# A change to a kernel

A Trainium2 kernel in Tile. Each change is traced through the code before it is run; then its result is given, and at the end why.

## The inputs

From the reference program:

~~~python
kernel_name = 'mk_gnn_ffn_d1_gnn_r8_6ff0ff'
~~~

The reference program's inputs, by name, type and shape:

~~~text
x: float32 [6250, 512]
src: int32 [100000]
dst: int32 [100000]
edge_attr_8: float32 [100000, 8]
L0_gnn_W: float32 [512, 512]
L0_gnn_b: float32 [512]
L0_gnn_w_att_src: float32 [8, 64]
L0_gnn_w_att_dst: float32 [8, 64]
L0_ffn_Wa: float32 [3, 160, 160]
L0_ffn_ba: float32 [3, 160]
L0_ffn_Ws: float32 [3, 160, 160]
L0_ffn_bs: float32 [3, 160]
~~~

## The kernel

This version passes the check below. Parts that the changes do not touch are left out, as marked.

~~~python
import math
from types import SimpleNamespace
import numpy as np
import concourse.bass as bass
import concourse.tile as tile
from concourse import mybir
from concourse.bass import ds
F32 = mybir.dt.float32
F32R = mybir.dt.float32r
BF16 = mybir.dt.bfloat16
I32 = mybir.dt.int32
AF = mybir.ActivationFunctionType
ALU = mybir.AluOpType
AX = mybir.AxisListType
SP_ONLY = [mybir.EngineType.SP]
IN_RANGE = "edge endpoints are node numbers"
P = 128
D = 512
HEADS = 8
HD = 64
HW_ = HD + 1
ROW = HEADS * HW_
CPW = 3
WE = CPW * P
SPAN = 64
RING = 48
EPS = 1e-5
FAR = 99999
NEG = -1.0e30
MAGIC = 12582912.0
RANGE = 80.0
RB = 7
EARLY = (4,7)
PB = 4
MARGIN = 1.6
ACT_HEADS = 2
GBUFS = 7
AB = 8
LATE = 5
TAIL = (2, 2)
NEAR = 0.1
YIELD = 0.5
SEM = 0.15
DMA = (0.7, 1.2)
LAG = (0, 0, 10, 12, 18)
RW = 2
SPLIT = ((0, 0), (0, 1), (0, 2), (1, 0), (1, 1), (2, 0))
NF = 6 * len(SPLIT)
FREE = ()
class Plan:
    def __init__(self, n, e):
        self.N, self.E = n, e
        self.NT = NT = -(-n // P)
        self.NP = NT * P
        self.NCH = -(-e // P)
        self.NW = -(-self.NCH // CPW)
        self.W0 = -(-self.NW // 2)
        self.NG = self.W0
        self.count = [self.W0, self.NW - self.W0]
        self.TB = TB = min(int(min(n, n * (self.W0 * WE / e) ** 2)) // P, NT - 1)
        self.span = [[], []]
        for g in range(self.NG):
            for k in range(2):
                i = self.window(g, k)
                if i is None:
                    self.span[k].append(SPAN)
                else:
                    rows = n * (min((i + 1) * WE, e) ** 2 - (i * WE) ** 2) / e**2
                    self.span[k].append(min(math.ceil(rows + 2 * math.sqrt(rows + 1)) + 2, SPAN))
        self.first = [np.cumsum([0] + [r - 1 for r in rows]) for rows in self.span]
        self.covers = self.first[0][-1] >= (TB + 1) * P and self.first[1][-1] >= (NT - TB) * P
        def group_of(t, s):
            w = math.sqrt(min((t + 1 - s) * P, n) / n) * e / WE
            g = math.ceil(w + MARGIN) if s == 0 else self.NW - 1 - math.floor(w - MARGIN)
            return min(max(int(g), 0), self.NG - 1)
        self.ready = {}
        for t in range(NT):
            self.ready[t] = self.NG - 1 if t == TB else group_of(t, 0 if t < TB else 1)
        order = sorted(range(NT), key=lambda t: (self.ready[t], t == TB, t))
        sizes, k = [], NT
        for c in TAIL if NT > 2 * PB else []:
            sizes.insert(0, c)
            k -= c
        while k > 0:
            sizes.insert(0, min(PB, k))
            k -= PB
        self.batches, i = [], 0
        for c in sizes:
            self.batches.append(order[i : i + c])
            i += c
    def window(self, g, s):
        return (g if s == 0 else self.NW - 1 - g) if 0 <= g < self.count[s] else None
    def late(self, b):
        return min(self.ready[t] for t in self.batches[b]) >= self.NG - LATE and len(self.batches[b]) <= CPW
    def ring_windows(self, g):
        age = [(g - k // 2) % (P // 2) for k in range(P)]
        return [self.window(g - a, k % 2) if a < RING else None for k, a in enumerate(age)]
def host_arrays(plan, x, src, dst, attr, W, b, wsrc, wdst, Wa, ba, Ws, bs):
    c = np.ascontiguousarray
    f = np.float32
    N, E, NT, NP, NCH, NW = plan.N, plan.E, plan.NT, plan.NP, plan.NCH, plan.NW
    A = {}
    xp = np.zeros((NP, D), f)
    xp[:N] = x
    A["x"] = xp
    xq = xp.reshape(P, NT, 4, P)
    A["xT"] = c(xq.transpose(1, 3, 2, 0)).reshape(NT, P, 4 * P)
    ep = NCH * P
    sp = np.zeros(ep, np.int32)
    sp[:E] = src
    dp = np.full(ep, FAR, np.int32)
    dp[:E] = dst
# ... lines 113 to 117 left out
    for g in range(plan.NG):
        for k in range(2):
            w = plan.window(g, k)
            for q in range(CPW):
                cho.append(w * CPW + q if w is not None and w * CPW + q < NCH else -1)
    cho = np.array(cho)
    good = cho >= 0
    NC = len(cho)
    def chunks(a, fill):
        o = np.full((NC,) + a.shape[1:], fill, a.dtype)
        o[good] = a[cho[good]]
        return o
# ... lines 130 to 141 left out
    LW = plan.LW = 4 * -(-(2 * plan.NG) // 4)
# ... lines 143 to 163 left out
    for t in range(NT):
# ... lines 165 to 168 left out
        for s in (0, 1) if t == plan.TB else (0,) if t < plan.TB else (1,):
            for gw, side in ((g + 1, s == 0), (g - RING, s == 1)):
                w = plan.window(gw, s)
                if w is not None and side:
                    above.append((anchor[w], (t + 1) * P))
                elif w is not None:
                    below.append((anchor[w], t * P))
    A["lo_q"] = lq
    nr = max(len(above), len(below))
    ready = np.zeros((1, 2, nr), np.int32)
    need = np.zeros((1, 2, nr), f)
# ... lines 180 to 198 left out
    for k, (Wt, bt) in enumerate(((Wa, ba), (Ws, bs))):
        l1[:, k * P : (k + 1) * P] = Wt[1][:P, :P].T
        l1[:, 2 * P + 32 * k : 2 * P + 32 * (k + 1)] = Wt[1][P:, :P].T
        for p in range(2):
            q = 2 * k + p
            for col, row in ((0, feat_rows[p][0]), (1, feat_rows[p][1]), (35, 4), (36, 5)):
                for r in range(row, 6 * len(SPLIT), 6):
                    l0[r, q * P : (q + 1) * P] = Wt[0][:P, col]
                    l0[r, 4 * P + 32 * q : 4 * P + 32 * (q + 1)] = Wt[0][P:, col]
# ... lines 208 to 219 left out
    K = np.zeros((P, 478), f)
# ... lines 221 to 225 left out
    K[:, 257:321] = np.tile(16 - np.arange(16), 4)
# ... lines 227 to 229 left out
    for c, (_, w) in enumerate(SPLIT):
        K[6 * c : 6 * c + 6, 473 + w] = 1
    for r in range(RB):
        K[[3 * r, 3 * r + 2], 476] = 1
        K[3 * r + 1, 477] = 1
    A["const"] = K
    return A
def bc(ap, shape):
    return ap.to_broadcast(shape)
def rsqrt_steps(nc, pool, v, n, out):
    i = pool.tile([P, n], I32, name="rs_i")
    t = pool.tile([P, n], F32, name="rs_t")
# ... lines 242 to 254 left out
def run_all(steps):
    for _ in steps:
        pass
class Thread:
    def __init__(self, rank, begin, make, end, order):
        self.rank, self.begin, self.make, self.end, self.order = rank, begin, make, end, order
        self.steps = None
class Scheduler:
    def __init__(self):
        self.free = dict.fromkeys("VPASG", 0.0)
        self.done = {}
        self.threads = []
        self.queue = 0.0
    def add(self, rank, begin, make, end=None, order=()):
        self.threads.append(Thread(rank, begin, make, end, order))
    def advance(self, th):
        try:
            s = next(th.steps)
        except StopIteration:
            self.threads.remove(th)
            if th.end is not None:
                self.done[th.end] = th.last
            return
        th.engine, th.cost = s[0], s[1]
        th.after = s[2] if len(s) > 2 else (None,)
        th.name = s[3] if len(s) > 3 else None
        th.delay = s[4] if len(s) > 4 else SEM
    def ready(self, th):
        t = th.t0
        for a in th.after:
            d = th.own if a is None or isinstance(a, str) else self.done
            if a not in d:
                return None
            t = max(t, d[a])
        return t
    def run(self):
        while self.threads:
            for th in list(self.threads):
                if th.steps is None and all(b in self.done for b in th.begin + th.order):
# ... lines 294 to 298 left out
            for e in "GVPAS":
                c = [(max(self.free[e], r), th) for th in self.threads if th.steps is not None and th.engine == e
                     for r in (self.ready(th),) if r is not None]
                if not c:
                    continue
                first = min(t for t, _ in c)
                t, th = min((x for x in c if x[0] <= first + NEAR), key=lambda x: (x[1].rank, x[0]))
                t, th = min((x for x in c if x[0] <= t + YIELD * th.cost), key=lambda x: (x[1].rank, x[0]))
                if best is None or t < best[0]:
                    best = (t, th)
# ... lines 309 to 323 left out
class Banks:
    def __init__(self, pool, n, sched=None):
        self.pool, self.n, self.sched = pool, n, sched
        self.taken, self.number, self.read = 0, {}, {}
        self.update()
    def update(self):
        if self.sched is not None:
            t = 0.0
            for m in (1, 2):
                k = self.taken - self.n + m - 1
                t = None if t is None else max(t, self.read[k]) if k in self.read else t if k < 0 else None
                if t is None:
                    self.sched.done.pop(("bank", m), None)
                else:
                    self.sched.done[("bank", m)] = t
    def take(self):
        t = self.pool.tile([P, D], F32, name="bank")
        self.number[id(t)] = (self.taken, t)
        self.taken += 1
        self.update()
        return t
    def free(self, t):
        k, _ = self.number.pop(id(t))
        if self.sched is not None:
            self.read[k] = self.sched.now + SEM
            self.update()
def program(tc, plan, x, xT, src_l, dst_l, dnx_l, attr_l, src_e, dst_e, attr_e, anchor, low, high,
            cov, lo_q, ready, need, W, vec, l0, l1, l2, fb0, fb1, fb2, const, out):
    nc = tc.nc
    N, NT, NP, NCH, NG = plan.N, plan.NT, plan.NP, plan.NCH, plan.NG
    NC, LW, TB = 2 * CPW * NG, plan.LW, plan.TB
    PSUM = bass.MemoryType.PSUM
    dram = tc.alloc_tile_pool(name="dram", bufs=1, space=bass.MemoryType.DRAM)
    cp = tc.alloc_tile_pool(name="cp", bufs=1)
    T = dram.tile([NP, ROW], F32, name="T")
    EDM = dram.tile([2 * NP + 2 * SPAN, 48], BF16, name="EDM")
    AGG = [dram.tile([NP + P, ROW], F32, name="AGG0"), dram.tile([NP + P, ROW], F32, name="AGG1")]
    ks = cp.tile([P, 478], F32, name="ks")
    iota = ks[:, 0:128]
    cmap = ks[:, 128:256].rearrange("p (w j) -> p w j", w=2)
    pmod = ks[:, 256:257]
    c16 = ks[:, 257:321]
    i16 = ks[:, 321:337]
    ident = ks[:, 337:465]
    pick = ks[:, 465:473]
    part = ks[:, 473:476]
    halves = ks[:, 476:478]
    src_sb = cp.tile([P, NC], I32, name="src_sb")
    lreg = cp.tile([1, LW], I32, name="lreg")
    dloc = cp.tile([P, NC], F32, name="dloc")
    dlb = cp.tile([P, NC], BF16, name="dlb")
    loq = cp.tile([P, NT], F32, name="loq")
    narrow = cp.tile([P, 1], F32, name="narrow")
    idb = cp.tile([P, P], BF16, name="idb")
    bad = cp.tile([1, 8], F32, name="bad")
    ones = cp.tile([P, P], F32, name="ones")
    mxb = cp.tile([P, 16], F32, name="mxb")
    ES = cp.tile([P, NT, HEADS], F32, name="ES")
    EV = cp.tile([P, NT, 16], F32, name="EV")
    E3 = cp.tile([P, NT, 3, 16], BF16, name="E3")
    w0 = cp.tile([NF, 5 * P], BF16, name="w0")
    w1 = cp.tile([P, 2 * P + 64 + 5 * P], F32, name="w1")
    w2 = cp.tile([P, 2 * P], F32, name="w2")
    q0 = cp.tile([P, 5], F32, name="q0")
    q1 = cp.tile([P, 5], F32, name="q1")
    q2 = cp.tile([P, 1], F32, name="q2")
    with tc.tile_pool(name="n1", bufs=1) as n1, tc.tile_pool(name="n2", bufs=2) as n2, \
            tc.tile_pool(name="n3", bufs=3) as n3, tc.tile_pool(name="n4", bufs=4) as n4, \
            tc.tile_pool(name="np", bufs=5, space=PSUM) as npp, \
            tc.tile_pool(name="nq", bufs=1, space=PSUM) as nq, tc.manual_schedule():
        xv = x.rearrange("(p t) d -> p t d", t=NT)
        Tv = T.rearrange("(p t) d -> p t d", t=NT)
        LEAD = RB + 3
        xr, xt, xs, pt, tr, s3s = {}, {}, {}, {}, {}, {}
        nm = n1.tile([P, NT], F32, name="nm")
        ssq = n1.tile([P, NT], F32, name="ssq")
        var = n1.tile([P, NT], F32, name="var")
        rstd = n1.tile([P, NT], F32, name="rstd")
        waste = n1.tile([P, D], F32, name="waste")
        starts = [0, EARLY[0]]
        while starts[-1] < NT:
            starts.append(starts[-1] + (RB if len(starts) > 2 else EARLY[1]))
        late = sum(EARLY)
        def load_x(t):
            if t < NT:
                xr[t] = n4.tile([P, D], F32, name="xr")
                nc.sync.dma_start(xr[t], xv[:, t, :])
        def load_xT(t):
            if t < NT:
                xt[t] = n4.tile([P, D], F32, name="xt")
                nc.sync.dma_start(xt[t], xT[t])
        def stats(t):
            if t < NT:
                nc.scalar.activation(waste, xr[t], AF.Copy, scale=-1.0 / D, accum_out=nm[:, t : t + 1])
                nc.scalar.activation(waste, xr[t], AF.Square, bias=nm[:, t : t + 1], accum_out=ssq[:, t : t + 1])
        def upper(t, e):
            if t < NT:
                xs[t] = [n3.tile([P, D], F32R, name=f"x{k}") for k in range(2)]
                if e is nc.scalar:
                    e.activation(xs[t][0], xt[t], AF.Copy)
                else:
                    e.tensor_copy(xs[t][0], xt[t])
        def lower(t):
            if t < NT:
                e = nc.gpsimd if t >= late and t % 4 == 1 else nc.vector
                e.tensor_tensor(out=xs[t][1], in0=xt[t], in1=xs[t][0], op=ALU.subtract)
        def deviations(t0):
            n = min(NT, starts[starts.index(t0) + 1]) - t0
            c = slice(t0, t0 + n)
            yield
            nc.vector.tensor_scalar(var[:, c], ssq[:, c], 1.0 / D, EPS, op0=ALU.mult, op1=ALU.add)
            yield from rsqrt_steps(nc, n2, var[:, c], n, rstd[:, c])
            if t0 < late:
                return
            sg = n2.tile([P, RB], F32, name="sg")
            s1 = n2.tile([P, RB], F32R, name="s1")
            s3 = n2.tile([P, RB, 3], F32, name="s3")
            yield
            nc.vector.tensor_tensor(out=sg[:, :n], in0=var[:, c], in1=rstd[:, c], op=ALU.mult)
            yield
            nc.vector.tensor_copy(s1[:, :n], sg[:, :n])
            yield
            nc.vector.tensor_copy(s3[:, :n, 0:2], bc(s1[:, :n, None], [P, n, 2]))
            yield
            nc.vector.tensor_tensor(out=s3[:, :n, 2:3], in0=sg[:, :n, None], in1=s1[:, :n, None], op=ALU.subtract)
            s3s[t0] = s3[:, :n, :].rearrange("p t k -> p (t k)")
        nc.vector.memset(ones, 1.0)
        nc.scalar.activation(waste[:, 0:1], ones[:, 0:1], AF.Copy)
        wts = []
        for oc in range(4):
            wts.append(n1.tile([P, D], F32, name=f"wt{oc}"))
            nc.sync.dma_start(wts[oc], W[oc * P : (oc + 1) * P, :])
            if oc == 1:
                nc.sync.dma_start(ks, const)
        vb = n1.tile([P, 3 * D], F32, name="vb")
        for t in range(4):
            load_xT(t)
            load_x(t)
            if t == 1:
                nc.sync.dma_start(vb, vec.to_broadcast([P, 3 * D]))
        nc.vector.memset(bad, 0.0)
        sT = [n1.tile([P // 2, P], F32, name=f"sT{k}") for k in range(2)]
        for a in sT:
            nc.vector.memset(a, 0.0)
        sT = [a.bitcast(F32R) for a in sT]
        zr = n1.tile([P, ROW], F32, name="zr")
        nc.gpsimd.memset(zr, 0.0)
        z = n1.tile([P, 48], BF16, name="z")
        nc.gpsimd.memset(z, 0.0)
        bT = n1.tile([P // 2, RB, D], F32, name="bT")
        nc.gpsimd.memset(bT, 0.0)
        WT = [n1.tile([P, 4, D], F32R, name=f"WT{k}") for k in range(2)]
        ms = n1.tile([P, 4], F32, name="ms")
        def center(oc):
            nc.scalar.activation(waste, wts[oc], AF.Copy, scale=-1.0 / D, accum_out=ms[:, oc : oc + 1])
            nc.vector.tensor_scalar(wts[oc], wts[oc], ms[:, oc : oc + 1], None, op0=ALU.add)
        def turn(oc):
            p_ = npp.tile([P, D], F32, name="pt")
            for kc in range(4):
                nc.tensor.transpose(p_[:, kc * P : (kc + 1) * P], wts[oc][:, kc * P : (kc + 1) * P], ident)
            pv_ = p_.rearrange("p (k o) -> p k o", k=4)
            o = [w[:, :, oc * P : (oc + 1) * P] for w in WT]
            nc.scalar.activation(o[0], pv_, AF.Copy)
            nc.vector.tensor_tensor(out=o[1], in0=pv_, in1=o[0], op=ALU.subtract)
        center(0)
        for oc in range(4):
            if oc < 3:
                center(oc + 1)
            turn(oc)
        for t in range(2):
            upper(t, nc.vector)
            lower(t)
        nc.vector.tensor_copy(idb, ident)
        h = P // 2
        b0 = n1.tile([h, D], F32R, name="b0")
        b1 = n1.tile([h, D], F32, name="b1")
        def bias_steps():
            yield
            nc.vector.tensor_copy(b0, vb[:h, 0:D])
            yield
            nc.vector.tensor_tensor(out=b1, in0=vb[:h, 0:D], in1=b0, op=ALU.subtract)
            yield
            nc.vector.tensor_scalar(b1, b1, halves[:h, 1:2], None, op0=ALU.mult)
            yield
            nc.vector.scalar_tensor_tensor(b1, b0, halves[:h, 0:1], b1, op0=ALU.mult, op1=ALU.add)
        for t in range(EARLY[0]):
            stats(t)
            load_x(t + 4)
        for _ in deviations(0):
            pass
        loi = n1.tile([1, LW], I32, name="loi")
        lon = n1.tile([1, LW], I32, name="lon")
        low_ = n1.tile([1, LW], I32, name="low")
        cvi = n1.tile([1, 2, LW], I32, name="cvi")
        ti = n1.tile([P, NC], I32, name="ti")
        tj = n1.tile([P, NC], I32, name="tj")
        lob = n1.tile([P, LW], I32, name="lob")
        lqi = n1.tile([P, NT], I32, name="lqi")
        nr = ready.shape[1] // 2
        rd = n1.tile([1, 2, nr], I32, name="rd")
        nd = n1.tile([1, 2, nr], F32, name="nd")
        v = n1.tile([P, NC], F32, name="v")
        vs = n1.tile([P, 1], F32, name="vs")
        sp = n1.tile([1, LW], F32, name="sp")
        df = n1.tile([1, 2, nr], F32, name="df")
        bx = n1.tile([1, 2], F32, name="bx")
        cf = n1.tile([1, LW], F32, name="cf")
        w0f = n1.tile([NF, 5 * P], F32, name="w0f")
        w0p = n1.tile([NF, 5 * P], BF16, name="w0p")
        w0s = n1.tile([NF, 5 * P], F32, name="w0s")
        aux = [(bT[3 * r : 3 * r + 3, r, :], b1[3 * r : 3 * r + 3, :]) for r in range(RB)]
        bT = bT.bitcast(F32R)
        aux += [
            (loi, anchor), (lon, high), (low_, low), (cvi, cov.rearrange("a (k n) -> a k n", k=2)), (rd, ready.rearrange("a (k n) -> a k n", k=2)),
            (nd, need.rearrange("a (k n) -> a k n", k=2)), (ti, dst_l), (tj, dnx_l), (lob, anchor.to_broadcast([P, LW])),
            (lqi, lo_q), (src_sb, src_l),
            (w0f, l0[:NF]), (w1, l1), (w2, l2), (q0, fb0), (q1, fb1), (q2, fb2), (EDM[0:SPAN, :], z[:SPAN, :]), (EDM[SPAN + NP : 2 * SPAN + NP, :], z[:SPAN, :]),
        ]
        for k, rows in ((0, range(0, TB * P + 1, P)), (1, range(SPAN, SPAN + (NT - TB) * P, P))):
            for r in rows if not plan.covers else sorted({rows[0], rows[-1]}):
                aux.append((AGG[k][r : r + P, :], zr))
        def index_steps():
            yield
            nc.vector.tensor_tensor(out=sp, in0=lon, in1=low_, op=ALU.subtract)
            nc.vector.tensor_tensor(out=sp, in0=sp, in1=cvi[:, 1, :], op=ALU.is_gt)
            yield
            nc.vector.tensor_reduce(out=bad[:, 1:2], in_=sp, axis=AX.X, op=ALU.add)
            nc.vector.tensor_tensor(out=df[:, 0, :], in0=rd[:, 0, :], in1=nd[:, 0, :], op=ALU.is_lt)
            nc.vector.tensor_tensor(out=df[:, 1, :], in0=rd[:, 1, :], in1=nd[:, 1, :], op=ALU.is_ge)
            yield
            nc.vector.tensor_reduce(out=bad[:, 2:3], in_=df.rearrange("p k n -> p (k n)"), axis=AX.X, op=ALU.add)
            yield
            nc.vector.tensor_tensor(out=v, in0=tj, in1=ti, op=ALU.is_lt)
            yield
            nc.vector.tensor_reduce(out=vs, in_=v, axis=AX.X, op=ALU.add)
            yield
            yield
            pv = nq.tile([P, D], F32, name="pv")
            nc.tensor.matmul(pv[0:1, 0:1], vs, ones[:, 0:1], start=True, stop=True)
            yield
            nc.vector.tensor_copy(bad[:, 0:1], pv[0:1, 0:1])
            nc.vector.tensor_tensor(
                out=dloc.rearrange("p (w c) -> p w c", c=CPW), in0=ti.rearrange("p (w c) -> p w c", c=CPW),
                in1=bc(lob[:, : 2 * NG, None], [P, 2 * NG, CPW]), op=ALU.subtract)
            yield
            nc.vector.tensor_reduce(out=bx[:, 0:1], in_=bad[:, 0:3], axis=AX.X, op=ALU.add)
            nc.vector.tensor_scalar(bx[:, 1:2], bx[:, 0:1], 1.0, None, op0=ALU.min)
            yield
            yield
            nc.tensor.matmul(pv[:, 1:2], ones[0:1, :], bx[:, 1:2], start=True, stop=True)
            yield
            nc.vector.tensor_scalar(narrow, pv[:, 1:2], -1.0, 1.0, op0=ALU.mult, op1=ALU.add)
            nc.vector.tensor_copy(dlb, dloc)
            nc.vector.tensor_copy(loq, lqi)
            yield
            lv, lrv = (a.rearrange("p (g k) -> p g k", k=2) for a in (loi, sp))
            nc.vector.tensor_scalar(lrv[:, :, 0:1], lv[:, :, 0:1], (TB + 1) * P - 1, None, op0=ALU.min)
            nc.vector.tensor_scalar(lrv[:, :, 1:2], lv[:, :, 1:2], TB * P, 0, op0=ALU.subtract, op1=ALU.max)
            yield
            nc.vector.tensor_tensor(out=cf, in0=cvi[:, 0, :], in1=sp, op=ALU.subtract)
            yield
            nc.vector.scalar_tensor_tensor(lreg, cf, bx[:, 1:2], sp, op0=ALU.mult, op1=ALU.add)
            for k in range(3):
                yield
                nc.vector.tensor_copy(w0p, w0f)
                if k < 2:
                    nc.vector.tensor_tensor(out=w0f, in0=w0f, in1=w0p, op=ALU.subtract)
                yield
                if k == 0:
                    nc.vector.tensor_scalar(w0s, w0p, part[:NF, 0:1], None, op0=ALU.mult)
                else:
                    nc.vector.scalar_tensor_tensor(w0s, w0p, part[:NF, k : k + 1], w0s, op0=ALU.mult, op1=ALU.add)
            yield
            nc.vector.tensor_copy(w0, w0s)
        work = index_steps()
        chain = bias_steps()
        m01, seen, nxt = {}, EARLY[0] - 1, EARLY[0]
        for t in range(NT + 3):
            if t >= 2:
                for _ in range(2):
                    if aux:
                        o, i_ = aux.pop(0)
                        nc.sync.dma_start(o, i_)
            t0 = max(a for a in starts if a <= t)
            if t < NT:
                pt[t] = npp.tile([P, D], F32, name="pt")
                steps = [(xs[t][a][:, kc * P : (kc + 1) * P], WT[b][:, kc, :]) for kc in range(4) for a, b in ((0, 0), (0, 1), (1, 0))]
                if t >= late:
                    steps.append((sT[starts.index(t0) % 2], bT[:, t - t0, :]))
                for i, (l, r) in enumerate(steps):
                    nc.tensor.matmul(pt[t], l, r, start=(i == 0), stop=(i == len(steps) - 1))
            if t + 1 in s3s:
                s3 = s3s.pop(t + 1)
                ps = nq.tile([P, D], F32, name="pq")
                nc.tensor.transpose(ps[: s3.shape[1], :P], s3, ident)
            load_xT(t + 4)
            k = t - 1
            if 0 <= k < NT:
                u = n2.tile([P, D], F32, name="u")
                uv = u.rearrange("p (h d) -> p h d", h=HEADS)
                tr[k] = n4.tile([P, HEADS, HW_], F32, name="tr")
                if k < late:
                    nc.vector.scalar_tensor_tensor(u, pt[k], rstd[:, k : k + 1], vb[:, 0:D], op0=ALU.mult, op1=ALU.add)
                else:
                    nc.scalar.activation(u, pt[k], AF.Copy, scale=rstd[:, k : k + 1])
                nc.vector.scalar_tensor_tensor(tr[k][:, :, 0:HD], uv, 0.2, uv, op0=ALU.mult, op1=ALU.max)
            upper(t + 2, nc.scalar)
            next(chain, None)
            lower(t + 2)
            while seen < min(t + LEAD, 2 * t + EARLY[0] + 1, NT + RB):
                seen += 1
                stats(seen)
                load_x(seen + 4)
            if t == 1:
                run_all(chain)
            if nxt < NT and seen + 1 >= starts[starts.index(nxt) + 1]:
                run_all(chain)
                chain = deviations(nxt)
                nxt = starts[starts.index(nxt) + 1]
            j = t - 2
            red = [(tr[j][:, :, HD], m01[j][0]), (EV[:, j, 0:HEADS], m01[j][1])] if 0 <= j < NT else []
            if red:
                next(chain, None)
                nc.vector.tensor_reduce(out=red[0][0], in_=red[0][1], axis=AX.X, op=ALU.add)
                next(chain, None)
            if 0 <= k < NT:
                m01[k] = []
                for q in range(2):
                    m = n2.tile([P, HEADS, HD], F32, name=f"m{q}")
                    wv = vb[:, (q + 1) * D : (q + 2) * D].rearrange("p (h d) -> p h d", h=HEADS)
                    (nc.gpsimd if k < NT - 1 else nc.vector).tensor_tensor(out=m, in0=tr[k][:, :, 0:HD], in1=wv, op=ALU.mult)
                    m01[k].append(m)
            if red:
                nc.sync.dma_start(Tv[:, j, :], tr[j].rearrange("p h d -> p (h d)"))
                nc.vector.tensor_reduce(out=red[1][0], in_=red[1][1], axis=AX.X, op=ALU.add)
                next(chain, None)
            if 0 <= t - 3 < NT:
                nc.scalar.activation(ES[:, t - 3, :, None], tr[t - 3][:, :, HD : HW_], AF.Copy)
            if t >= 8 and (t % 2 == 0 or t > 30):
                next(work, None)
            next(chain, None)
            if t + 1 in starts[2:] and t + 1 < NT:
                nc.vector.tensor_copy(sT[starts.index(t + 1) % 2][: s3.shape[1], :], ps[: s3.shape[1], :P])
            if t + (1 if t < EARLY[0] else 2) in starts:
                run_all(chain)
        for o, i_ in aux:
            nc.sync.dma_start(o, i_)
        run_all(work)
        mm = n1.tile([P, 16], F32, name="mm")
        esv = ES.rearrange("p t h -> p h t")
        nc.vector.tensor_reduce(out=mm[:, 0:8], in_=esv, axis=AX.X, op=ALU.max)
        nc.vector.tensor_reduce(out=mm[:, 8:16], in_=esv, axis=AX.X, op=ALU.min)
        nc.vector.tensor_scalar(mm[:, 8:16], mm[:, 8:16], -1.0, None, op0=ALU.mult)
        pm = nq.tile([P, D], F32, name="pq")
        nc.tensor.transpose(pm[:16, :P], mm, ident)
        mc = n1.tile([16, 1], F32, name="mc")
        nc.vector.tensor_reduce(out=mc, in_=pm[:16, :P], axis=AX.X, op=ALU.max)
        mcb = n1.tile([16, P], F32, name="mcb")
        nc.vector.tensor_scalar(mcb, ones[:16, :], mc, None, op0=ALU.mult)
        pb = nq.tile([P, D], F32, name="pq")
        nc.tensor.matmul(pb[:, 0:16], mcb, ident[:16, :16], start=True, stop=True)
        nc.vector.tensor_copy(mxb, pb[:, 0:16])
    nc.vector.tensor_tensor(out=EV[:, :, 8:16], in0=EV[:, :, 0:8], in1=bc(mxb[:, None, 0:8], [P, NT, 8]), op=ALU.add)
    nc.vector.scalar_tensor_tensor(EV[:, :, 8:16], EV[:, :, 8:16], 0.2, EV[:, :, 8:16], op0=ALU.mult, op1=ALU.max)
    for k in range(3):
        nc.vector.tensor_copy(E3[:, :, k, :], EV)
        if k < 2:
            nc.vector.tensor_tensor(out=EV, in0=EV, in1=E3[:, :, k, :], op=ALU.subtract)
    nc.sync.dma_start(EDM[SPAN : SPAN + NP, :].rearrange("(p t) c -> p t c", t=NT), E3.rearrange("p t k c -> p t (k c)"))
    sr = cp.tile([1, 8], F32, name="sr")
    nc.vector.tensor_tensor(out=sr, in0=mxb[0:1, 0:8], in1=mxb[0:1, 8:16], op=ALU.add)
    nc.vector.tensor_scalar(sr, sr, RANGE, None, op0=ALU.is_le)
    nc.vector.tensor_scalar(sr, sr, -1.0, 1.0, op0=ALU.mult, op1=ALU.add)
    nc.vector.tensor_reduce(out=bad[:, 3:4], in_=sr, axis=AX.X, op=ALU.add)
    def residual(ag, xs, rs, nm, ssq):
        agv = ag.rearrange("p (h d) -> p h d", h=HEADS)
        yield "V", 0.07
        nc.vector.tensor_scalar(rs, agv[:, :, HD], 1e-37, None, op0=ALU.max)
        yield "V", 0.12
        nc.vector.reciprocal(rs, rs)
        yield "V", 0.6
        nc.vector.tensor_tensor(out=agv[:, :, 0:HD], in0=agv[:, :, 0:HD], in1=bc(rs[:, :, None], [P, HEADS, HD]), op=ALU.mult)
        yield "V", 0.6
        xv_ = xs.rearrange("p (h d) -> p h d", h=HEADS)
        nc.vector.tensor_tensor(out=xv_, in0=xv_, in1=agv[:, :, 0:HD], op=ALU.add)
        yield "A", 0.61
        nc.scalar.activation(ag[:, 0:D], xs, AF.Copy, scale=-1.0 / D, accum_out=nm)
        yield "A", 0.71
        nc.scalar.activation(ag[:, 0:D], xs, AF.Square, bias=nm, accum_out=ssq)
    def features(nt, p1, p2, banks, xs, nm, ssq, F, got):
        X2 = p1.tile([P, nt, 112], F32, name="X2")
        var = p1.tile([P, nt], F32, name="var2")
        rstd = p1.tile([P, nt], F32, name="rstd2")
        nmr = p2.tile([P, nt], F32, name="nmr")
        sc = p2.tile([P, nt], F32, name="sc")
        yield "V", 0.07
        nc.vector.tensor_scalar(var, ssq, 1.0 / D, EPS, op0=ALU.mult, op1=ALU.add)
        yield from rsqrt_steps(nc, p1, var, nt, rstd)
        yield "V", 0.07
        nc.vector.tensor_tensor(out=nmr, in0=nm, in1=rstd, op=ALU.mult)
        yield "V", 0.07, FREE
        nc.vector.tensor_scalar(sc, rstd, 1.0, None, op0=ALU.add)
        for i in range(nt):
            yield "A", 0.37, (None,) if i == 0 else FREE, "x2"
            nc.scalar.activation(X2[:, i, 0:107], xs[:, i, 0:107], AF.Identity, bias=nmr[:, i : i + 1], scale=rstd[:, i : i + 1])
        got(nmr, sc)
        V = p1.tile([P, nt, 4, 16], F32, name="V")
        mx = p1.tile([P, nt, 4], F32, name="mx")
        ft = p1.tile([P, nt, 4], F32, name="ft")
        gk = p1.tile([P, nt, 3], F32, name="gk")
        mk = p2.tile([P, nt, 2], F32, name="mk")
        ac = p2.tile([P, nt, 1], F32, name="ac")
        yield "V", 0.34, ("x2",), "V"
        nc.vector.scalar_tensor_tensor(V.rearrange("p t a b -> p t (a b)"), X2[:, :, 16:80], 0.5, bc(c16[:, None, :], [P, nt, 64]),
                                       op0=ALU.is_gt, op1=ALU.mult)
        FT = p1.tile([P, nt, len(SPLIT), 6], BF16, name="FT")
        cuts = [[i for i, (a, _) in enumerate(SPLIT) if a == k] for k in range(3)]
        yield "V", 0.2, FREE
        nc.vector.memset(FT, 0.0)
        yield "V", 0.34, ("V",), "max"
        nc.vector.tensor_reduce(out=mx, in_=V, axis=AX.X, op=ALU.max)
        for k, c in enumerate(cuts):
            yield "V", 0.1, ("x2",) if k == 0 else ("cut",), "cut"
            nc.vector.tensor_copy(FT[:, :, c[0] : c[-1] + 1, 4:6], bc(X2[:, :, None, 105:107], [P, nt, len(c), 2]))
            if k == 0:
                yield "V", 0.08, ("max",), "max"
# ... lines 750 to 753 left out
            if k == 0:
                yield "V", 0.1, ("max",), "max"
                c = cuts[0]
                nc.vector.tensor_tensor(out=FT[:, :, c[0] : c[-1] + 1, 0:4], in0=bc(ft[:, :, None, :], [P, nt, len(c), 4]),
                                        in1=bc(mx[:, :, None, :], [P, nt, len(c), 4]), op=ALU.subtract)
        yield "P", 0.11 * nt, ("max", "cut", ("bank", 1)), "pf"
        bank = banks.take()
# ... lines 761 to 777 left out
    def normed(nt, xs, nmr, sc):
        for i in range(nt):
            yield "A", 0.71, FREE
            nc.scalar.activation(xs[:, i, :], xs[:, i, :], AF.Identity, bias=nmr[:, i : i + 1], scale=sc[:, i : i + 1])
    def ffn(sched, rank, key, begin, b, p1, hp, banks):
# ... lines 783 to 786 left out
        def step(name):
            return ("ffn", key, name)
        def first(q):
            ps[q] = banks.take()
            nc.tensor.matmul(ps[q][:, :n], w0[:, q * P : (q + 1) * P], b.F[:, :n], start=True, stop=True)
# ... lines 792 to 809 left out
        def products():
            H.extend(hp.tile([P, 5, n], F32, name=f"H{k}") for k in range(2))
# ... lines 812 to 831 left out
        def relus():
            for layer, qb in enumerate((q0, q1)):
                for q in ((4, 0, 1, 2, 3), (0, 1, 2, 3, 4))[layer]:
                    yield "A", ua, (step(("p", layer, q)),), step(("a", layer, q))
                    nc.scalar.activation(H[layer][:, q, :], ps[q][:, :n], AF.Relu, bias=qb[:, q : q + 1])
                    banks.free(ps[q])
            yield "A", ua, (step("y"),), step("yt")
            ps["yt"] = yt = p1.tile([P, n], F32, name="yt")
            nc.scalar.activation(yt, ps["y"][:, :n], AF.Identity, bias=q2)
            banks.free(ps["y"])
        def changes():
            (mk, ac), O = b.marks, b.xs
            y = p1.tile([P, nt, 3], F32, name="y")
            y2 = p1.tile([P, nt, 3], F32, name="y2")
            oh = p1.tile([P, nt, 2, 16], F32, name="oh")
# ... lines 847 to 854 left out
            yield "V", 0.08
            nc.vector.tensor_scalar(y2, y, 0.0, 15.0, op0=ALU.max, op1=ALU.min)
            yield "V", 0.08, FREE
            nc.vector.scalar_tensor_tensor(y, y, 0.5, bc(ac, [P, nt, 3]), op0=ALU.is_gt, op1=ALU.mult)
# ... lines 859 to 873 left out
    with tc.tile_pool(name="gp", bufs=GBUFS) as gp, tc.tile_pool(name="sp2", bufs=2) as sp2, tc.tile_pool(name="ep", bufs=1) as ep, \
            tc.tile_pool(name="fp", bufs=1) as fp, tc.tile_pool(name="f2", bufs=2) as f2, tc.tile_pool(name="hp", bufs=1) as hp, \
            tc.tile_pool(name="pA", bufs=1, space=PSUM) as pA, tc.tile_pool(name="pL", bufs=1, space=PSUM) as pL, \
            tc.tile_pool(name="pB", bufs=5, space=PSUM) as pB, tc.manual_schedule():
        ring = ep.tile([P, ROW], F32, name="ring")
        nc.vector.memset(ring, 0.0)
        FF = []
        for r in range(2):
            FF.append(ep.tile([NF, PB * P], BF16, name=f"F{r}"))
        NR = 5
        EB = []
        for r in range(NR):
            eb = ep.tile([P, 2, 48], BF16, name=f"eb{r}")
            nc.vector.memset(eb, 0.0)
            EB.append(eb)
        H2 = ROW // 2
        LX = pL.tile([P, D], F32, name="LX")
        L = LX.bitcast(BF16)[:, 0:WE]
        X = LX[:, WE // 2 : WE // 2 + CPW * 32].rearrange("p (c w k) -> p c w k", w=2, k=16)
        AA = pA.tile([P, 2, D], F32, name="A")
        A = AA[:, :, :H2]
        HV = HEADS - ACT_HEADS
        lo_vals = {}
        attrs = {}
        class Group:
            def __init__(self, g):
                self.g, self.c0 = g, g * 2 * CPW
                self.per = []
                for k in range(2):
                    w = plan.window(g, k)
                    self.per.append(0 if w is None else min(CPW, NCH - w * CPW))
                self.nw = 2 if self.per[1] else 1
                self.whole = self.per == [CPW, CPW]
                self.last = max((w, n - 1) for w, n in enumerate(self.per) if n)
            def gather(self, w, j):
                if (w, j) == (0, 0):
                    self.G = gp.tile([P, 2 * CPW, ROW], F32, name="G")
                    self.Gv = self.G.rearrange("p (w c) (h d) -> p w c h d", w=2, h=HEADS)
                c = self.c0 + w * CPW + j
                nc.gpsimd.indirect_dma_start(out=self.G[:, w * CPW + j, :], out_offset=None, in_=T[:, :],
                                             in_offset=bass.IndirectOffsetOnAxis(ap=src_sb[:, c : c + 1], axis=0))
            def attributes(self):
                k = 2 * CPW * HEADS
                n = min(AB, NG - self.g)
                a = attrs[self.g // AB] = sp2.tile([P, AB * k], F32, name="at")
                nc.sync.dma_start(a[:, : n * k], attr_l[:, self.g * k : (self.g + n) * k])
            def edm(self):
                g = self.g
                if g % 2 == 0:
                    _, rv = nc.values_load_multi_w_load_instructions(
                        lreg[0:1, 2 * g : 2 * g + 4], engines=SP_ONLY, min_val=0, max_val=NP - 1,
                        skip_runtime_bounds_check_because=IN_RANGE)
                    for k in range(4):
                        lo_vals[2 * g + k] = rv[k]
                for w in range(self.nw):
                    nc.sync.dma_start(EB[g % NR][64 * w : 64 * w + 64, w, :], EDM[ds(lo_vals[2 * g + w] + (SPAN, TB * P + 1)[w], SPAN), :])
            def spread(self):
                for w in range(2):
                    for c in range(CPW):
                        k = self.c0 + w * CPW + c
                        nc.tensor.transpose(L[64 * w : 64 * w + 64, c * P : (c + 1) * P], bc(dlb[:, k : k + 1], [P, SPAN]), idb,
                                            tile_position=(0, 64 * w))
            def select_rows(self):
                self.ST = sp2.tile([P, WE], BF16, name="ST")
                nc.vector.tensor_scalar(self.ST, L, pmod, None, op0=ALU.is_equal)
            def expand(self):
                eb = EB[self.g % NR]
                for c in range(CPW):
                    for part in range(3):
                        nc.tensor.matmul(X[:, c], self.ST[:, c * P : (c + 1) * P], eb[:, :, 16 * part : 16 * part + 16],
                                         start=(part == 0), stop=(part == 2))
            def parts(self):
                if self.whole:
                    return [(slice(0, 2), slice(0, CPW))]
                return [(slice(w, w + 1), slice(0, n)) for w, n in enumerate(self.per) if n]
            def scores(self, k):
                if k == 0:
                    self.Z = sp2.tile([P, 2, CPW, HEADS], F32, name="Z")
                Xv = X.rearrange("p c w k -> p w c k")
                for w, c in self.parts():
                    Z = self.Z[:, w, c, :]
                    if k == 0:
                        nc.vector.tensor_tensor(out=Z, in0=self.Gv[:, w, c, :, HD], in1=Xv[:, w, c, 0:8], op=ALU.add)
                    elif k == 1:
                        nc.vector.scalar_tensor_tensor(Z, Z, 0.2, Z, op0=ALU.mult, op1=ALU.max)
                    else:
                        nc.vector.tensor_tensor(out=Z, in0=Z, in1=Xv[:, w, c, 8:16], op=ALU.subtract)
            def exps(self):
                for w, c in self.parts():
                    nc.scalar.activation(self.Gv[:, w, c, :, HD], self.Z[:, w, c, :], AF.Exp, scale=narrow)
            def weights(self):
                self.Wt = sp2.tile([P, 2, CPW, HEADS], F32, name="Wt")
                k = self.g % AB * 2 * CPW * HEADS
                at = attrs[self.g // AB][:, k : k + 2 * CPW * HEADS].rearrange("p (w c h) -> p w c h", w=2, h=HEADS)
                for w, c in self.parts():
                    nc.vector.tensor_tensor(out=self.Wt[:, w, c, :], in0=self.Gv[:, w, c, :, HD], in1=at[:, w, c, :], op=ALU.mult)
            def select_edges(self):
                c0 = self.c0
                self.S = sp2.tile([P, 2 * CPW, SPAN], F32, name="S")
                dl = dloc[:, c0 : c0 + 6].rearrange("p (w c) -> p w c", w=2)
                nc.vector.tensor_tensor(out=self.S.rearrange("p (w c) j -> p w c j", w=2), in0=bc(dl[:, :, :, None], [P, 2, CPW, SPAN]),
                                        in1=bc(cmap[:, :, None, :], [P, 2, CPW, SPAN]), op=ALU.is_equal)
            def messages(self, engine, w):
                n = self.per[w]
                if n == 0:
                    return
                G, Wt = self.Gv[:, w], self.Wt[:, w]
                if engine == "V":
                    nc.vector.tensor_tensor(out=G[:, :n, 0:HV, 0:HD], in0=G[:, :n, 0:HV, 0:HD],
                                            in1=bc(Wt[:, :n, 0:HV, None], [P, n, HV, HD]), op=ALU.mult)
                else:
                    for j in range(n):
                        for h in range(HV, HEADS):
                            nc.scalar.activation(G[:, j, h, 0:HD], G[:, j, h, 0:HD], AF.Copy, scale=Wt[:, j, h : h + 1])
            def sums(self, c):
                for h in range(2):
                    for w in range(self.nw):
                        if c < self.per[w]:
                            nc.tensor.matmul(A[64 * w : 64 * w + 64, h, :], self.S[:, 3 * w + c, :],
                                             self.G[:, 3 * w + c, H2 * h : H2 * h + H2], start=(c == 0), stop=(c == self.per[w] - 1),
                                             tile_position=(0, 64 * w), skip_group_check=True)
            def evacuate(self):
                self.R = sp2.tile([P, 2, H2], F32, name="R", bufs=RW + 1)
                k = 64 * self.nw
                nc.scalar.activation(self.R[:k], A[:k], AF.Copy)
            def write_ring(self):
                Rf = self.R.rearrange("p a b -> p (a b)")
                kr = (2 * self.g) % P
                nc.sync.dma_start(ring[kr : kr + self.nw, :], Rf[63 : 63 + self.nw, :])
            def write(self, w):
                g, Rf = self.g, self.R.rearrange("p a b -> p (a b)")
                r = plan.span[w][g]
                r0, r1 = (0, r - 1) if w == 0 else (SPAN + 1 - r, SPAN)
                nc.sync.dma_start(AGG[w][ds(lo_vals[2 * g + w] + (1 - w + r0), r1 - r0), :], Rf[64 * w + r0 : 64 * w + r1, :])
        sched = Scheduler()
        banks = Banks(pB, 5, sched)
        before = ("before",)
        sched.done[before] = 0.0
        sched.done[("EDM",)] = 12.0
        def label(kind, g):
            return (kind, g) if g >= 0 else before
        both = ep.tile([P, ROW], F32, name="both")
        def gather(q):
            for w in range(2):
                for j in range(q.per[w]):
                    yield "G", 1.04, (), ("G", q.g) if (w, j) == q.last else None, (4 * P * ROW,)
                    q.gather(w, j)
        def edm(q):
            if q.g % AB == 0:
                yield "S", 0.45, (label("W", q.g - AB - 1),), ("at", q.g // AB), (4 * P * AB * 2 * CPW * HEADS,)
                q.attributes()
            yield "S", 0.75 * q.nw, (), ("E", q.g), (2 * SPAN * 96,)
            q.edm()
# ... lines 1027 to 1047 left out
        def edges(q):
            yield "V", 0.47, (label("A", q.g - 2),), ("S", q.g)
            q.select_edges()
        def messages(q):
            for w in range(q.nw):
                yield "A", 0.24 * q.per[w] * ACT_HEADS, (("W", q.g),), ("mA", q.g, w)
                q.messages("A", w)
# ... lines 1055 to 1083 left out
        class Batch:
            def __init__(self, bi):
                self.bi, self.ts = bi, plan.batches[bi]
                self.nt = len(self.ts)
            def buffers(self):
                self.rs = f2.tile([P, self.nt, HEADS], F32, name="rs", bufs=3)
                self.st = f2.tile([P, 2, self.nt], F32, name="st2", bufs=3)
                if plan.late(self.bi):
                    G = gp.tile([P, 2 * CPW, ROW], F32, name="G").rearrange("p c r -> p (c r)")
                    self.ag, self.xs = (G[:, k * CPW * ROW :][:, : self.nt * r].rearrange("p (t r) -> p t r", r=r) for k, r in enumerate((ROW, D)))
                else:
                    self.ag = f2.tile([P, self.nt, ROW], F32, name="ag")
                    self.xs = f2.tile([P, self.nt, D], F32, name="xs", bufs=3)
# ... lines 1097 to 1109 left out
            def heads(self, i):
                t = self.ts[i]
                Q = f2.tile([P, P], F32, name="Q")
# ... lines 1113 to 1116 left out
                for h in range(2):
                    pq.append(banks.take())
                    nc.tensor.matmul(pq[h][:, :H2], Q, ring[:, h * H2 : (h + 1) * H2], start=True, stop=True)
                for h in range(2):
# ... lines 1121 to 1127 left out
            def residual(self, i):
                return residual(self.ag[:, i, :], self.xs[:, i, :], self.rs[:, i, :], self.st[:, 0, i : i + 1], self.st[:, 1, i : i + 1])
            def first(self):
                def got(*a):
                    self.norm = a
                    sched.done[("norm", self.bi)] = sched.now
                self.F = FF[self.bi % 2]
                self.marks = yield from features(self.nt, fp, f2, banks, self.xs, self.st[:, 0], self.st[:, 1], self.F, got)
            def store(self):
                for i, t in enumerate(self.ts):
                    yield "S", 0.45, (), None, (4 * D * P,)
                    nc.sync.dma_start(out[t * P : (t + 1) * P, :], self.xs[:, i, :])
        for bi, ts in enumerate(plan.batches):
            b = Batch(bi)
            rank, rh, rr, r1, r2 = (max(plan.ready[t] for t in ts) + l + 1e-3 * (bi + 1) for l in LAG)
            for i, t in enumerate(ts):
                n = order.index(t)
                ready = ("w", plan.ready[t])
                if i > 0:
                    room = ()
                elif plan.late(bi):
                    room = (("G", NG - 1), label("A", NG - GBUFS + sum(plan.late(k) for k in range(bi))))
                else:
                    before_ = plan.batches[bi - 2] if bi > 1 else ()
# ... lines 1152 to 1154 left out
                sched.add(rr, (("heads", n),), lambda b=b, i=i: b.residual(i), ("residual", n))
            last = tuple(("residual", k) for k in range(n + 1 - len(ts), n + 1))
            sched.add(r1, last + (label("first", bi - 1), label("normed", bi - 2), label("second", bi - 2)), b.first, ("first", bi))
            sched.add(r1, (("norm", bi),), lambda b=b: normed(b.nt, b.xs, *b.norm), ("normed", bi))
# ... lines 1159 to 1162 left out
    bs_ = cp.tile([1, 1], F32, name="bs_")
    bi_ = cp.tile([1, 1], I32, name="bi_")
    nc.vector.tensor_reduce(out=bs_, in_=bad, axis=AX.X, op=ALU.add)
    nc.vector.tensor_scalar(bs_, bs_, 1.0, None, op0=ALU.min)
    nc.vector.tensor_copy(bi_, bs_)
    flag = nc.values_load(bi_[0:1, 0:1], min_val=0, max_val=1, skip_runtime_bounds_check_because="a count cut to 1")
    with tc.If(flag > 0):
        with tc.tile_pool(name="s1", bufs=1) as s1, tc.tile_pool(name="sP", bufs=1, space=PSUM) as sP, \
                tc.tile_pool(name="sF", bufs=2, space=PSUM) as sF:
            base = s1.tile([P, 1], F32, name="base")
            nc.vector.memset(base, 0.0)
            def edge_scores(j):
                si = s1.tile([P, 1], I32, name="si")
                di = s1.tile([P, 1], I32, name="di")
                nc.sync.dma_start(si, src_e[ds(j, 1)].rearrange("a p c -> (a p) c"))
                nc.sync.dma_start(di, dst_e[ds(j, 1)].rearrange("a p c -> (a p) c"))
                dc = s1.tile([P, 1], I32, name="dc")
                nc.vector.tensor_scalar(dc, di, N - 1, SPAN, op0=ALU.min, op1=ALU.add)
                G = s1.tile([P, ROW], F32, name="sG")
                EG = s1.tile([P, 3, 16], BF16, name="sEG")
# ... lines 1183 to 1187 left out
                e = s1.tile([P, 8], F32, name="se")
# ... lines 1189 to 1192 left out
                dl = s1.tile([P, 1], F32, name="sdl")
                nc.vector.tensor_tensor(out=dl, in0=di, in1=base, op=ALU.subtract)
                S = s1.tile([P, P], F32, name="sS")
                nc.vector.tensor_scalar(S, iota, dl, None, op0=ALU.is_equal)
                pt = sP.tile([P, D], F32, name="spt")
                nc.tensor.transpose(pt[:, :P], S, ident)
                ST = s1.tile([P, P], F32, name="sST")
                nc.vector.tensor_copy(ST, pt[:, :P])
                return G, Gv, e, S, ST
            with tc.For_i(0, NT, 1) as t:
                m = s1.tile([P, 8], F32, name="sm")
                acc = s1.tile([P, 1, ROW], F32, name="sacc")
                nc.vector.memset(m, NEG)
                nc.vector.memset(acc, 0.0)
                with tc.For_i(0, NCH, 1) as j:
                    G, Gv, e, S, ST = edge_scores(j)
                    ng = s1.tile([P, P], F32, name="sng")
                    nc.vector.tensor_scalar(ng, ST, 1.0, -NEG, op0=ALU.subtract, op1=ALU.mult)
                    for h4 in range(2):
                        Rr = s1.tile([P, 4, P], F32, name="sRr")
                        nc.vector.tensor_tensor(out=Rr, in0=bc(ident[:, None, :], [P, 4, P]),
                                                in1=bc(e[:, 4 * h4 : 4 * h4 + 4, None], [P, 4, P]), op=ALU.mult)
                        pe = sP.tile([P, D], F32, name="spe")
# ... lines 1216 to 1218 left out
                        mr = s1.tile([P, 4], F32, name="smr")
                        nc.vector.tensor_reduce(out=mr, in_=Rr, axis=AX.X, op=ALU.max)
                        nc.vector.tensor_tensor(out=m[:, 4 * h4 : 4 * h4 + 4], in0=m[:, 4 * h4 : 4 * h4 + 4], in1=mr, op=ALU.max)
                with tc.For_i(0, NCH, 1) as j:
                    G, Gv, e, S, ST = edge_scores(j)
                    at = s1.tile([P, 8], F32, name="sat")
                    nc.sync.dma_start(at, attr_e[ds(j, 1)].rearrange("a p c -> (a p) c"))
                    pe = sP.tile([P, D], F32, name="spe")
                    nc.tensor.matmul(pe[:, 0:8], ST, m, start=True, stop=True)
                    nc.vector.tensor_tensor(out=e, in0=e, in1=pe[:, 0:8], op=ALU.subtract)
                    nc.vector.tensor_scalar(e, e, 0.0, None, op0=ALU.min)
                    nc.scalar.activation(Gv[:, :, HD], e, AF.Exp)
                    nc.vector.tensor_tensor(out=at, in0=at, in1=Gv[:, :, HD], op=ALU.mult)
                    nc.vector.tensor_tensor(out=Gv[:, :, 0:HD], in0=Gv[:, :, 0:HD], in1=bc(at[:, :, None], [P, HEADS, HD]), op=ALU.mult)
                    for h in range(2):
                        pa = sP.tile([P, D], F32, name="spe")
                        nc.tensor.matmul(pa[:, :H2], S, G[:, H2 * h : H2 * h + H2], start=True, stop=True)
                        nc.vector.tensor_tensor(out=acc[:, 0, H2 * h : H2 * h + H2], in0=acc[:, 0, H2 * h : H2 * h + H2], in1=pa[:, :H2], op=ALU.add)
                xs = s1.tile([P, 1, D], F32, name="sxs")
                nc.sync.dma_start(xs[:, 0, :], x[ds(t * P, P), :])
                rs = s1.tile([P, HEADS], F32, name="srs")
                st = s1.tile([P, 2], F32, name="sst")
                b = SimpleNamespace(nt=1, xs=xs, F=s1.tile([NF, P], BF16, name="sF1"))
                sched = Scheduler()
                banks = Banks(sF, 2, sched)
                def first():
                    b.marks = yield from features(1, s1, s1, banks, xs, st[:, 0:1], st[:, 1:2], b.F, lambda *a: setattr(b, "norm", a))
# ... lines 1246 to 1254 left out
def kernel(x, src, dst, edge_attr_8, L0_gnn_W, L0_gnn_b, L0_gnn_w_att_src, L0_gnn_w_att_dst,
# ... lines 1256 to 1264 left out
    for name, a in arrays.items():
        a = np.ascontiguousarray(a)
        feed[f"in_{name}_dram"] = a
        args[name] = nc.dram_tensor(f"in_{name}_dram", a.shape, mybir.dt.from_np(a.dtype), kind="ExternalInput").ap()
    args["out"] = nc.dram_tensor("out_0_dram", (plan.NP, D), F32, kind="ExternalOutput").ap()
# ... lines 1270 to 1274 left out
~~~

## The check

Each version is built for the chip and then run in the instruction-level simulator with its race detector on. The run must end, and the outputs must be finite and agree with the reference within bounds. A version can fail by a data race, a semaphore race, a deadlock, NaN or inf, wrong values, a read of memory that it has not written, or a refusal by the build. The simulator fills memory that was never written with NaN and refuses most reads of bytes that still belong to an earlier tile. Tile gives a tile its slot at its first write; tiles of one tag take their slots in the order in which the code first writes them, while other ready work may be reordered; a deadlock over slots is found when the kernel is built.

## Change 1, to the kernel above

~~~diff
--- before.py
+++ after.py
@@ -30,7 +30,7 @@
 MAGIC = 12582912.0
 RANGE = 80.0
 RB = 7
-EARLY = (4,7)
+SETS = (3,5,2)
 PB = 4
 MARGIN = 1.6
 ACT_HEADS = 2
@@ -400,10 +400,10 @@
         var = n1.tile([P, NT], F32, name="var")
         rstd = n1.tile([P, NT], F32, name="rstd")
         waste = n1.tile([P, D], F32, name="waste")
-        starts = [0, EARLY[0]]
+        starts = [0]
         while starts[-1] < NT:
-            starts.append(starts[-1] + (RB if len(starts) > 2 else EARLY[1]))
-        late = sum(EARLY)
+            starts.append(starts[-1] + (SETS[len(starts) - 1] if len(starts) <= len(SETS) else RB))
+        late = starts[2]
         def load_x(t):
             if t < NT:
                 xr[t] = n4.tile([P, D], F32, name="xr")
@@ -506,7 +506,7 @@
             nc.vector.tensor_scalar(b1, b1, halves[:h, 1:2], None, op0=ALU.mult)
             yield
             nc.vector.scalar_tensor_tensor(b1, b0, halves[:h, 0:1], b1, op0=ALU.mult, op1=ALU.add)
-        for t in range(EARLY[0]):
+        for t in range(SETS[0]):
             stats(t)
             load_x(t + 4)
         for _ in deviations(0):
@@ -597,7 +597,7 @@
             nc.vector.tensor_copy(w0, w0s)
         work = index_steps()
         chain = bias_steps()
-        m01, seen, nxt = {}, EARLY[0] - 1, EARLY[0]
+        m01, seen, nxt = {}, SETS[0] - 1, SETS[0]
         for t in range(NT + 3):
             if t >= 2:
                 for _ in range(2):
@@ -630,7 +630,7 @@
             upper(t + 2, nc.scalar)
             next(chain, None)
             lower(t + 2)
-            while seen < min(t + LEAD, 2 * t + EARLY[0] + 1, NT + RB):
+            while seen < min(t + LEAD, 2 * t + SETS[0] + 1, NT + RB):
                 seen += 1
                 stats(seen)
                 load_x(seen + 4)
@@ -664,7 +664,7 @@
             next(chain, None)
             if t + 1 in starts[2:] and t + 1 < NT:
                 nc.vector.tensor_copy(sT[starts.index(t + 1) % 2][: s3.shape[1], :], ps[: s3.shape[1], :P])
-            if t + (1 if t < EARLY[0] else 2) in starts:
+            if t + (1 if t < SETS[0] else 2) in starts:
                 run_all(chain)
         for o, i_ in aux:
             nc.sync.dma_start(o, i_)
~~~

### Trace

1. The diff in order.
 - The constant `EARLY = (4,7)` goes and `SETS = (3,5,2)` comes.
 - `starts` begins as `[0]` and grows by `SETS[...]`, then by `RB`. `late` becomes `starts[2]`. This sets batch slices of `var`, `ssq`, `rstd`, the slot of `sT` and the index into `bT`.
 - The pre-loop `stats`/`load_x` range becomes `SETS[0]`; it touches `xr` (n4, 4 slots), `nm`, `ssq`.
 - `seen` and `nxt` start at 2 and 3.
 - The `while seen` bound becomes `2 * t + 4`.
 - The `run_all(chain)` test uses `SETS[0]`.
 No tile, tag, shape or semaphore call is added.

2. `starts` by hand. Length 1: `len(starts) <= 3`, so SETS[0]=3 gives 3. Length 2: +5 gives 8. Length 3: +2 gives 10. Length 4: +RB gives 17, then 24, 31 and so on until NT is reached. The list is [0, 3, 8, 10, 17, 24, ...] and `late` is 8. The old list was [0, 4, 11, 18, ...] with `late` 11. All set sizes are at most 7, so they fit `sg`, `s1`, `s3` of [P, RB] and `bT` of RB columns.

3. Is `xr` loaded before each `stats`? `load_x(0..3)` runs first. The pre-loop gives stats 0, 1, 2 with loads 4, 5, 6. `deviations(0)` has n=3 and reads `ssq[:, 0:3]`, exactly what has been written. In the loop `seen` rises one at a time, `stats(seen)` then `load_x(seen + 4)`, so the load for tile 7 follows stats(3), which frees its slot. Every load precedes its statistics by four places and every slot reuse comes after its last reader in program order. No wait points forward.

4. Does each set get its statistics before `deviations`?
 - t=0: bound min(10, 4), `seen`=4. `seen + 1`=5 is below 8.
 - t=1: bound 6, `seen`=6; 7 is below 8. `run_all(chain)` finishes `bias_steps`.
 - t=2: bound 8, `seen`=8; 9 >= 8, so `chain = deviations(3)`, `nxt`=8. It reads columns 3..7, all covered.
 - t=3: bound 10, `seen`=10; 11 >= 10, so `deviations(8)`, `nxt`=10, columns 8 and 9.
 - t=4: `seen`=12. t=5: `seen`=14, and 15 is below 17.
 - t=6: bound min(16, 16), `seen`=16; 17 >= 17, so the old chain is run out and `deviations(10)` is created for columns 10..16.
 - t=13: `seen`=23, 24 >= 24, so `deviations(17)`. Later sets are created at s-4.
 Each slice is covered.

5. Is `rstd[:, k]` written before its read at t=k+1? Columns 0..2 come from the pre-loop. Column 3 is read at t=4. At t=2 the test `t < SETS[0]` picks 1, and 3 is in `starts`, so `deviations(3)` is run out in trip 2. Column 8 is read at t=9, and its chain is done in trip 6. Column 10 is read at t=11. At t=6, 6+2=8 is in `starts`, so `run_all(chain)` also finishes `deviations(10)`. Column 17: created t=13, run out at t=15, read at t=18. The body of `rsqrt_steps` is partly left out; its temporaries are shaped by n, and n of 2, 3 or 5 is below the former maximum 7. The reads come in time.

6. The short set is the suspicious one: could one chain replace another before `s3s` is filled? The replacement at t=6 is preceded by `run_all(chain)`, so `s3s[8]` exists before `deviations(10)` starts, and `s3s[10]` exists by the end of trip 6. Both are then live at once. `s3` is in n2 with bufs=2, so the two occupy two slots. `s3s[8]` is popped and transposed at t=7, `s3s[10]` at t=9. The third `s3` is created in `deviations(17)`, from t=13 on, after both transposes in program order. The same holds for `sg` and `s1`, whose readers are inside their own generators. No slot cycle and no overwritten tile.

7. `sT` and PSUM. At t=7, `t + 1 in s3s` holds: `ps` is `pq`, rows 0..5, transposed from [P, 6]. The copy at the end of trip 7 runs because 8 is in `starts[2:]`; it writes `sT[2 % 2]`=sT[0], rows 0..5, from rows the transpose wrote. Trips 8 and 9 read sT[0] with `bT[:, 0, :]` and `bT[:, 1, :]`. At t=9 the other slot, sT[1], takes 21 rows for 10..16. At t=16 sT[0] takes the set of 17; its last readers were the matmuls of t=9. The `pq` bank (one slot) is written at t=7, read at t=7, and written again at t=9, so the reuse has its reader behind it. The name `s3` at each copy was bound in the same trip.

8. Do unused rows of `sT` spoil the sum? Rows 6..20 of sT[0] are zero from the memset at t=8, 9. In `bT[:, r, :]` only rows 3r..3r+2 are nonzero, as `aux` places them, and the rest are zeros from the memset. A short last set leaves finite stale rows against zero rows. The product is exact zero.

9. With `late` moved from 11 to 8, is `bT` filled before its first read at t=8? `aux` pops two entries a trip from t=2: entries 0,1 at t=2, 2,3 at t=3, 4,5 at t=4, 6 at t=5. All seven `bT` rows are issued before the matmul of t=8. Their source `b1` is finished at t=1, before the first DMA at t=2. The DMA-to-matmul edge is a tracked dependency on the tile. This closes.

10. Do both uses of `late` agree? A tile with t>=8 gets the extra matmul step, and for k>=8 `u` is the ScalarE copy scaled by `rstd` with no bias; for k<8 `vb` adds the bias and no extra step was issued. `deviations` returns early for t0<8 and makes `s3s` for 8 onward. So each tile has the bias once. The matmul group's start and stop come from `len(steps)`, 13 or 12, one bank. `lower` sends tile 9 to GpSimd with SBUF operands only, which keeps clear of the bar on GpSimd touching PSUM that the Trainium skill's PSUM page states.

11. The end. `starts[-1] >= NT`, so `starts.index(nxt) + 1` exists while `nxt < NT`. The last set needs `seen` >= s+6, at most NT+5; the bound NT+RB permits it. `t + 1 < NT` guards the copy at the tail. `index_steps` keeps its trips and its `aux` order. No printed line still names `EARLY`, and space does not grow.

12. Weighing: no step leaves a fault. The riskiest new access is the copy of `ps` into `sT` at t=7 for the two-tile set; `run_all(chain)` in trip 6, before `deviations(10)`, closes it, with the two slots of `s3` holding both sets. The forecast is that the version passes.

Verdict before the run: it passes the check (chance of passing: 93 in 100).

### Result

The version passed the check.

## Why change 1 passed

A near version read memory that it had not written, or went out of bounds:

~~~text
RuntimeError: Attempt to read data for sbuf tensor rstd_107 (id: 29) accessed memory that's uninitialized
~~~

From that version to this one:

~~~diff
--- before.py
+++ after.py
@@ -31,5 +31,5 @@
 RANGE = 80.0
 RB = 7
-EARLY = (3,7)
+SETS = (3,5,2)
 PB = 4
 MARGIN = 1.6
@@ -401,8 +401,8 @@
         rstd = n1.tile([P, NT], F32, name="rstd")
         waste = n1.tile([P, D], F32, name="waste")
-        starts = [0, EARLY[0]]
+        starts = [0]
         while starts[-1] < NT:
-            starts.append(starts[-1] + (RB if len(starts) > 2 else EARLY[1]))
-        late = sum(EARLY)
+            starts.append(starts[-1] + (SETS[len(starts) - 1] if len(starts) <= len(SETS) else RB))
+        late = starts[2]
         def load_x(t):
             if t < NT:
@@ -507,5 +507,5 @@
             yield
             nc.vector.scalar_tensor_tensor(b1, b0, halves[:h, 0:1], b1, op0=ALU.mult, op1=ALU.add)
-        for t in range(EARLY[0]):
+        for t in range(SETS[0]):
             stats(t)
             load_x(t + 4)
@@ -598,5 +598,5 @@
         work = index_steps()
         chain = bias_steps()
-        m01, seen, nxt = {}, EARLY[0] - 1, EARLY[0]
+        m01, seen, nxt = {}, SETS[0] - 1, SETS[0]
         for t in range(NT + 3):
             if t >= 2:
@@ -631,5 +631,5 @@
             next(chain, None)
             lower(t + 2)
-            while seen < min(t + LEAD, t * 3 // 2 + EARLY[0] + 1, NT + RB):
+            while seen < min(t + LEAD, 2 * t + SETS[0] + 1, NT + RB):
                 seen += 1
                 stats(seen)
@@ -665,5 +665,5 @@
             if t + 1 in starts[2:] and t + 1 < NT:
                 nc.vector.tensor_copy(sT[starts.index(t + 1) % 2][: s3.shape[1], :], ps[: s3.shape[1], :P])
-            if t + (1 if t < EARLY[0] else 2) in starts:
+            if t + (1 if t < SETS[0] else 2) in starts:
                 run_all(chain)
         for o, i_ in aux:
~~~

The place that could most easily break is `rstd` at the start of the second set. Trip t reads `rstd[:, k : k + 1]` with k = t-1 before it reaches the `while seen` loop, so column 3, read at t=4, must be complete by the end of trip 3. `deviations(3)` is created only once `seen + 1` reaches the next start.

Here `SETS = (3,5,2)` makes that start 8. At t=2 the bound `2 * t + SETS[0] + 1` is 8, so `seen` is 8 and the chain is created. Since 2 < 3 and 3 is in `starts`, `run_all(chain)` finishes it in trip 2.

The near version had `EARLY = (3,7)`, so the next start was 10, and the bound was `t * 3 // 2 + EARLY[0] + 1`. `seen` ended at 7 in trip 2 and 8 in trip 3, and 9 is below 10. Column 3 was read at t=4 with no chain created. The message names `rstd_107` as uninitialized, and column 3 is the likely read.

The five-tile set decides it: even the old bound's 7 at t=2 would meet 8 (not run). With seven tiles and the new bound, creation comes at t=3, after the trip-2 `run_all` (not run). The rule, each column written before its trip, comes from code and message.

On a chip. No chip run of this version is shown, and a pass in the simulator leaves that open.

The trace in hindsight. Steps 4 and 5 decided it: they ran `seen` trip by trip, found `deviations(3)` created at t=2 and finished in that trip, and placed the read of column 3 at t=4. The near version fails on exactly this margin. Step 12 ranked the `ps` copy into `sT` as the riskiest access, while the near version's run shows the tighter point was `rstd` column 3, which step 5 had closed. Step 5 touched the partly left-out `rsqrt_steps`, and said so. The result settles that doubt for set sizes 2, 3 and 5.

To carry over. When the set sizes or the look-ahead bound of a software-pipelined loop change, compute for each early set the trip in which its last input statistic appears, and compare it with both the trip that runs the chain out and the trip that first reads the set's result.
